# Double-buffered discard output for the ScalarE degree count, with a self-wait on its completion semaphore, in a raw-Bass pre-norm graph layer

A Trainium2 kernel in raw Bass, reviewed for correctness before it was run.

## The reference

~~~python
import numpy as np
import jax
import jax.numpy as jnp
def _softmax(x, axis=-1):
    return jax.nn.softmax(x, axis=axis)
def _gelu(x):
    return jax.nn.gelu(x, approximate=True)
def _silu(x):
    return jax.nn.silu(x)
def _sigmoid(x):
    return jax.nn.sigmoid(x)
def _layernorm(x, axis=-1, eps=1e-05):
    m = jnp.mean(x, axis=axis, keepdims=True)
    v = jnp.var(x, axis=axis, keepdims=True)
    return (x - m) / jnp.sqrt(v + eps)
def _scatter_add(tgt, idx, src, axis=0):
    return tgt.at[idx].add(src)
def _segment_sum(src, seg, n):
    return jax.ops.segment_sum(src, seg, n)
kernel_name = 'mk_adj_preln_d1_adj_r2_907318'
def setup_inputs(seed: int=0):
    np.random.seed(seed)
    _w = jnp.asarray
    def _rec_inputs():
        import jax
        import jax.numpy as jnp
        _gk = jax.random.key(seed)
        x = -0.0002928 + 1 * jax.random.normal(jax.random.fold_in(_gk, 1), (8192, 256), jnp.float32)
        _w = (1.0 + jnp.arange(8192, dtype=jnp.float32)) ** (-0.5)
        _w = _w / _w.mean()
        _pij = jnp.clip(0.000244141 * _w[:, None] * _w[None, :], 0.0, 1.0)
        _a = jax.random.uniform(jax.random.fold_in(_gk, 2), (8192, 8192)) < _pij
        adj = _a.astype(jnp.int32)
        return (x, adj)
    x, adj = _rec_inputs()
    def _L0_gnn_setup():
        import jax, jax.numpy as jnp
        import numpy as np
        N, D_IN, D_OUT = (4096, 256, 256)
        key = jax.random.key(seed)
        ks = jax.random.split(key, 8)
        scale_in = 1.0 / np.sqrt(D_IN)
        scale_cat = 1.0 / np.sqrt(2 * D_OUT)
        return {'x': jax.random.normal(ks[0], (N, D_IN), dtype=jnp.float32), 'adj': jax.random.randint(ks[1], (N, N), 0, 2, dtype=jnp.int32), 'W_self': jax.random.uniform(ks[2], (D_IN, D_OUT), jnp.float32, -scale_in, scale_in), 'b_self': jax.random.uniform(ks[3], (D_OUT,), jnp.float32, -scale_in, scale_in), 'W_nb': jax.random.uniform(ks[4], (D_IN, D_OUT), jnp.float32, -scale_in, scale_in), 'b_nb': jax.random.uniform(ks[5], (D_OUT,), jnp.float32, -scale_in, scale_in), 'W_comb': jax.random.uniform(ks[6], (2 * D_OUT, D_OUT), jnp.float32, -scale_cat, scale_cat), 'b_comb': jax.random.uniform(ks[7], (D_OUT,), jnp.float32, -scale_cat, scale_cat)}
    _L0_gnn_all = _L0_gnn_setup()
    _L0_gnn_in = {k: v for k, v in _L0_gnn_all.items() if k in ('W_self', 'b_self', 'W_nb', 'b_nb', 'W_comb', 'b_comb')}
    del _L0_gnn_all
    return {'x': x, 'adj': adj, 'L0_gnn_W_self': _L0_gnn_in['W_self'], 'L0_gnn_b_self': _L0_gnn_in['b_self'], 'L0_gnn_W_nb': _L0_gnn_in['W_nb'], 'L0_gnn_b_nb': _L0_gnn_in['b_nb'], 'L0_gnn_W_comb': _L0_gnn_in['W_comb'], 'L0_gnn_b_comb': _L0_gnn_in['b_comb']}
def reference(x, adj, L0_gnn_W_self, L0_gnn_b_self, L0_gnn_W_nb, L0_gnn_b_nb, L0_gnn_W_comb, L0_gnn_b_comb):
    import jax
    import jax.numpy as jnp
    def _L0_gnn_ref(x, adj, W_self, b_self, W_nb, b_nb, W_comb, b_comb):
        import jax, jax.numpy as jnp
        import numpy as np
        N, D_IN, D_OUT = (4096, 256, 256)
        mask = (adj > 0).astype(x.dtype)
        deg = jnp.sum(mask, axis=1, keepdims=True)
        agg = mask @ x / jnp.maximum(deg, 1.0)
        self_f = x @ W_self + b_self
        nb_f = agg @ W_nb + b_nb
        combined = jnp.concatenate([self_f, nb_f], axis=-1)
        out = combined @ W_comb + b_comb
        return jax.nn.relu(out)
    h = jnp.maximum(_layernorm(x, axis=-1), 0.0)
    x = x + _L0_gnn_ref(h, adj, L0_gnn_W_self, L0_gnn_b_self, L0_gnn_W_nb, L0_gnn_b_nb, L0_gnn_W_comb, L0_gnn_b_comb)
    return x
_drawn_inputs = setup_inputs
def setup_inputs(seed=0):
    import zlib
    import numpy as np
    out = dict(_drawn_inputs(seed))
    spreads = {}
    factors = {'L0_gnn_b_self': 5.996, 'L0_gnn_b_nb': 5.291, 'L0_gnn_b_comb': 3.152}
    for name, (base, spread) in spreads.items():
        noise = np.random.default_rng([zlib.crc32(name.encode()), seed]).standard_normal(out[name].shape)
        drawn = base * np.exp(spread * noise) if base else spread * noise
        out[name] = jnp.asarray(drawn.astype(out[name].dtype))
    for name, factor in factors.items():
        out[name] = (out[name] * factor).astype(out[name].dtype)
    return out
~~~

## The kernel before

This version failed with a data race:

~~~text
RaceCondition: Single-core race (core 0)
WRITE(counted) without proper synchronization with prior op WRITE(counted) which is Activation instruction #62, but this WRITE is only synchronized with Activation instructions through #60.
Prior Instruction I-1371 : ACT Activation wait:S[masked]>=16 out=[dt.uint8@counted_set:[[2048, 128], [1, 2048]], dt.float32@deg_part_set+15:[[32, 128], [1, 1]]] in=[dt.uint8@mask_set+6144:[[8192, 128], [1, 2048]], 0, 1, 0] func=ActivationFunctionType.Copy  update:S[counted_rows]++1
Current Instruction I-1373 : ACT Activation wait:S[masked]>=17 out=[dt.uint8@counted_set:[[2048, 128], [1, 2048]], dt.float32@deg_part_set+16:[[32, 128], [1, 1]]] in=[dt.uint8@mask_set:[[8192, 128], [1, 2048]], 0, 1, 0] func=ActivationFunctionType.Copy  update:S[counted_rows]++1
~~~

~~~python
from contextlib import ExitStack
import concourse.bass as bass
from concourse import mybir
F32 = mybir.dt.float32
F16 = mybir.dt.float16
FP8 = mybir.dt.float8e4
I32 = mybir.dt.int32
U32 = mybir.dt.uint32
U8 = mybir.dt.uint8
ALU = mybir.AluOpType
ACT = mybir.ActivationFunctionType
P = 128
QUAD = 4
LANE = P // QUAD
SUB = 4
SCALE = 2.0 ** 11
ONE_BYTE = 64
EDGE = 2.0
EPS = 1e-5
STAGES = 4
MASKS = 4
XRING = 4
DONE = 16
def graph_layer(nc, x, adj, w_self, b_self, w_nb, b_nb, w_comb, b_comb, out):
    N, D = x.shape
    HALVES = D // P
    SPAN = N // QUAD
    WORDS = SPAN // SUB
    CHUNKS = SPAN // (LANE * SUB)
    ROWS = N // CHUNKS
    GROUPS = ROWS // LANE
    TILES = N // P
    PAIRS = (CHUNKS - 2) // 2
    assert D == 2 * P and ROWS == 512 and GROUPS == 16 and CHUNKS % 2 == 0
    assert GROUPS % STAGES == 0 and GROUPS % MASKS == 0 and CHUNKS % XRING == 0
    adj_v = adj.rearrange("(a c l s) (b f) -> a c l s b f", a=QUAD, c=CHUNKS, l=LANE, s=SUB, b=QUAD)
    x_v = x.rearrange("(a c l s) d -> a c l (s d)", a=QUAD, c=CHUNKS, l=LANE, s=SUB)
    out_v = out.rearrange("(a c l s) d -> a c l (s d)", a=QUAD, c=CHUNKS, l=LANE, s=SUB)
    with ExitStack() as ctx:
        def sb(name, shape, dt):
            return ctx.enter_context(nc.sbuf_tensor(name, shape, dt))
        def sem(name):
            return ctx.enter_context(nc.semaphore(name))
        mask_t = sb("mask_t", [P, 2, CHUNKS, GROUPS, LANE], U32)
        h16 = sb("h16", [P, 2, TILES, D], F16)
        stage = sb("stage", [P, STAGES, SPAN], I32)
        mask = sb("mask", [P, MASKS, SPAN], U8)
        counted = sb("counted", [P, SPAN], U8)
        x_again = sb("x_again", [P, 2, SUB, D], F32)
        sum_t = sb("sum_t", [P, HALVES, ROWS], F32)
        h_t = sb("h_t", [P, HALVES, ROWS], F32)
        w1 = sb("w1", [P, HALVES, D], F32)
        w2 = sb("w2", [P, HALVES, D], F32)
        c_row = sb("c_row", [P, D], F32)
        ident16 = sb("ident16", [P, P], F16)
        fold = sb("fold", [P, QUAD, P], F16)
        layer = sb("layer", [P, 2, D], F32)
        deg_part = sb("deg_part", [P, 2, GROUPS], F32)
        deg16 = sb("deg16", [P, GROUPS], F16)
        deg = sb("deg", [P, SUB], F32)
        rdeg = sb("rdeg", [P, SUB], F32)
        spare = mask_t[:, 1, :, :, :].rearrange("p c g l -> p (c g l)").bitcast(F32)
        cursor = [0]
        def early(n):
            cursor[0] += n
            assert cursor[0] <= CHUNKS * ROWS
            return spare[:, cursor[0] - n:cursor[0]]
        x_ring = early(XRING * SUB * D).rearrange("p (e s d) -> p e s d", e=XRING, s=SUB)
        ws = early(HALVES * D).rearrange("p (h n) -> p h n", h=HALVES)
        wn = early(HALVES * D).rearrange("p (h n) -> p h n", h=HALVES)
        wc = early(2 * HALVES * D).rearrange("p (h n) -> p h n", h=2 * HALVES)
        ws_t = early(HALVES * D).rearrange("p (m k) -> p m k", m=HALVES)
        wn_t = early(HALVES * D).rearrange("p (m k) -> p m k", m=HALVES)
        ident = early(P)
        ones = early(P)
        b_cols = early(2 * HALVES)
        b_wide = early(2 * HALVES * P).rearrange("p (h m) -> p h m", h=2 * HALVES)
        bc_row = layer[:, 0, :]
        stats = early(2 * SUB * 6).rearrange("p (e s k) -> p e s k", e=2, s=SUB)
        mean_var = early(2 * SUB * 2).rearrange("p (e s k) -> p e s k", e=2, s=SUB)
        var_s = early(2 * SUB).rearrange("p (e s) -> p e s", e=2)
        rstd = early(2 * SUB).rearrange("p (e s) -> p e s", e=2)
        power = early(SUB)
        banks = [ctx.enter_context(nc.psum_tensor(f"bank{n}", [P, ROWS], F32)) for n in range(8)]
        sum_ps = [banks[0:2], banks[2:4]]
        h_ps = banks[4:6]
        out_ps = [b[:, :].rearrange("p (w n) -> p w n", w=2) for b in banks[6:8]]
        stage_full = [sem(f"stage_full{n}") for n in range(STAGES)]
        masked = sem("masked")
        transposed = sem("transposed")
        counted_rows = sem("counted_rows")
        x_full = [sem(f"x_full{n}") for n in range(XRING)]
        stats_done = sem("stats_done")
        aggr_done = sem("aggr_done")
        var_ready = sem("var_ready")
        rstd_ready = sem("rstd_ready")
        normed = sem("normed")
        clipped = sem("clipped")
        high_ready = sem("high_ready")
        low_ready = sem("low_ready")
        w_loaded = sem("w_loaded")
        zeroed = sem("zeroed")
        ident_ready = sem("ident_ready")
        fold_ready = sem("fold_ready")
        wide_ready = sem("wide_ready")
        w_turned = sem("w_turned")
        wt_ready = sem("wt_ready")
        w_product = sem("w_product")
        w_ready = sem("w_ready")
        main_done = sem("main_done")
        sum_copied = sem("sum_copied")
        h_turned = sem("h_turned")
        h_copied = sem("h_copied")
        deg16_ready = sem("deg16_ready")
        deg_summed = sem("deg_summed")
        deg_clamped = sem("deg_clamped")
        rdeg_ready = sem("rdeg_ready")
        projected = sem("projected")
        out_read = sem("out_read")
        added = sem("added")
        x_again_full = [sem(f"x_again_full{n}") for n in range(2)]
        out_ready = sem("out_ready")
        stored = sem("stored")
        block = ctx.enter_context(nc.Block())
        def mask_words(n_slot):
            return mask[:, n_slot, :].bitcast(U32)
        @block.sync
        def _(sp):
            def load_group(s, g):
                sub, a = divmod(g, QUAD)
                for q in range(QUAD):
                    sp.dma_start(stage[LANE * q:LANE * (q + 1), g % STAGES, :],
                                 adj_v[a, s, :, sub, q, :]).then_inc(stage_full[g % STAGES], DONE)
            def load_x(dst, s, q, signal):
                sp.dma_start(dst[LANE * q:LANE * (q + 1), :], x_v[q, s, :, :]).then_inc(signal, DONE)
            for e in range(CHUNKS):
                if e >= XRING:
                    sp.wait_ge(low_ready, e - XRING + 1)
                for q in range(QUAD):
                    load_x(x_ring[:, e % XRING, :, :].rearrange("p s d -> p (s d)"), e, q, x_full[e % XRING])
                if e >= STAGES:
                    sp.wait_ge(masked, e - STAGES + 1)
                load_group(0, e)
            def load_chunk(s, g0, g1):
                for g in range(g0, g1):
                    sp.wait_ge(masked, s * GROUPS + (g - STAGES + 1))
                    load_group(s, g)
            def reload_x(s, parity, first=False):
                if not first:
                    sp.wait_ge(stored, (s - 1) * (QUAD * DONE))
                for q in range(QUAD):
                    load_x(x_again[:, parity, :, :].rearrange("p s d -> p (s d)"), s, q, x_again_full[parity])
            def store(s, parity):
                sp.wait_ge(out_ready, s * SUB + SUB)
                for q in range(QUAD):
                    sp.dma_start(out_v[q, s, :, :],
                                 x_again[LANE * q:LANE * (q + 1), parity, :, :].rearrange("p s d -> p (s d)")
                                 ).then_inc(stored, DONE)
            load_chunk(1, 0, GROUPS)
            reload_x(0, 0, first=True)
            reload_x(1, 1, first=True)
            with sp.Fori(0, PAIRS) as k:
                for par in range(2):
                    s = k * 2 + (2 + par)
                    load_chunk(s, 0, GROUPS)
                    store(k * 2 + par, par)
                    reload_x(k * 2 + (2 + par), par)
            store(CHUNKS - 2, 0)
            store(CHUNKS - 1, 1)
            sp.wait_ge(stored, CHUNKS * QUAD * DONE)
        @block.gpsimd
        def _(pool):
            pool.memset(ident, 0.0).then_inc(zeroed, 1)
            pool.memset(ones, 1.0).then_inc(zeroed, 1)
            pool.memset(power, -0.5).then_inc(zeroed, 1)
            pool.memset(fold[:, :, :], 0.0).then_inc(zeroed, 1)
            pool.wait_ge(zeroed, 4)
            pool.affine_select(out=ident, in_=ident, compare_op=ALU.not_equal, fill=1.0, base=0,
                               pattern=[[-1, P]], channel_multiplier=1).then_inc(ident_ready, 1)
            def rstd_of(e, slot):
                pool.wait_ge(aggr_done, (e + 1) * SUB)
                pool.tensor_scalar(var_s[:, slot, :], mean_var[:, slot, :, 1], EPS, SCALE ** -2,
                                   ALU.add, ALU.mult).then_inc(var_ready, 1)
                pool.wait_ge(var_ready, e + 1)
                pool.tensor_tensor(rstd[:, slot, :], var_s[:, slot, :], power, ALU.pow).then_inc(rstd_ready, 1)
            def remainder(e, slot, tiles):
                pool.wait_ge(high_ready, e + 1)
                pool.tensor_tensor(h16[:, 1, tiles, :], x_ring[:, slot, :, :], h16[:, 0, tiles, :],
                                   ALU.subtract).then_inc(low_ready, 1)
            rstd_of(0, 0)
            for e in range(CHUNKS):
                if e + 1 < CHUNKS:
                    rstd_of(e + 1, (e + 1) % 2)
                remainder(e, e % XRING, slice(SUB * e, SUB * (e + 1)))
        @block.scalar
        def _(act):
            act.dma_start(wc, w_comb.rearrange("(h p) n -> p h n", p=P)).then_inc(w_loaded, DONE)
            act.dma_start(ws, w_self.rearrange("(h p) n -> p h n", p=P)).then_inc(w_loaded, DONE)
            act.dma_start(wn, w_nb.rearrange("(h p) n -> p h n", p=P)).then_inc(w_loaded, DONE)
            act.dma_start(bc_row, b_comb.rearrange("(a n) -> a n", a=1).partition_broadcast(P)).then_inc(w_loaded, DONE)
            act.dma_start(b_cols[:, 0:HALVES], b_self.rearrange("(h p) -> p h", p=P),
                          allow_slow_non_contiguous=True).then_inc(w_loaded, DONE)
            act.dma_start(b_cols[:, HALVES:2 * HALVES], b_nb.rearrange("(h p) -> p h", p=P),
                          allow_slow_non_contiguous=True).then_inc(w_loaded, DONE)
            act.wait_ge(w_loaded, 6 * DONE)
            act.wait_ge(zeroed, 4)
            for j in range(2 * HALVES):
                act.activation(b_wide[:, j, :], ones, ACT.Copy, scale=b_cols[:, j:j + 1]).then_inc(wide_ready, 1)
            act.wait_ge(w_turned, 1)
            act.activation(ws_t.rearrange("p m k -> p (m k)"), banks[4][:, :], ACT.Copy).then_inc(wt_ready, 1)
            act.activation(wn_t.rearrange("p m k -> p (m k)"), banks[5][:, :], ACT.Copy).then_inc(wt_ready, 1)
            act.wait_ge(w_product, 1)
            act.activation(w1[:, :, :].rearrange("p h n -> p (h n)"), banks[6][:, :], ACT.Copy).then_inc(w_ready, 1)
            act.activation(w2[:, :, :].rearrange("p h n -> p (h n)"), banks[7][:, :], ACT.Copy).then_inc(w_ready, 1)
            def count(s, g, parity):
                act.wait_ge(masked, s * GROUPS + (g + 1))
                act.activation(counted[:, :], mask[:, g % MASKS, :], ACT.Copy,
                               accum_out=deg_part[:, parity, g:g + 1]).then_inc(counted_rows, 1)
            for e in range(CHUNKS):
                act.wait_ge(normed, SUB * (e + 1))
                act.activation(x_ring[:, e % XRING, :, :], x_ring[:, e % XRING, :, :], ACT.Relu).then_inc(clipped, 1)
                act.wait_ge(clipped, e + 1)
                act.activation(h16[:, 0, SUB * e:SUB * (e + 1), :], x_ring[:, e % XRING, :, :],
                               ACT.Copy).then_inc(high_ready, 1)
                count(0, e, 0)
            def chunk_counts(s, parity, wait):
                if wait:
                    act.wait_ge(deg16_ready, s - 1)
                for g in range(GROUPS):
                    count(s, g, parity)
            def drain(s, parity, first=False):
                act.wait_ge(main_done, s + 1)
                if not first:
                    act.wait_ge(projected, s * SUB)
                for half in range(HALVES):
                    act.activation(sum_t[:, half, :], sum_ps[parity][half][:, :], ACT.Copy).then_inc(sum_copied, 1)
                act.wait_ge(h_turned, s + 1)
                for half in range(HALVES):
                    act.activation(h_t[:, half, :], h_ps[half][:, :], ACT.Copy).then_inc(h_copied, 1)
            chunk_counts(1, 1, False)
            drain(0, 0, first=True)
            chunk_counts(2, 0, True)
            with act.Fori(0, PAIRS - 1) as k:
                for par in range(2):
                    drain(k * 2 + (1 + par), 1 - par)
                    chunk_counts(k * 2 + (3 + par), 1 - par, True)
            drain(CHUNKS - 3, 1)
            chunk_counts(CHUNKS - 1, 1, True)
            drain(CHUNKS - 2, 0)
            drain(CHUNKS - 1, 1)
        @block.tensor
        def _(pe):
            pe.wait_ge(w_loaded, 6 * DONE)
            pe.wait_ge(ident_ready, 2)
            for w, bank in ((ws, banks[4]), (wn, banks[5])):
                for m in range(HALVES):
                    for kk in range(HALVES):
                        at = m * D + kk * P
                        mm = pe.transpose(bank[:, at:at + P], w[:, kk, m * P:(m + 1) * P], ident)
            mm.then_inc(w_turned, 1)
            pe.wait_ge(wt_ready, 2)
            for n, (w_t, bank) in enumerate(((ws_t, banks[6]), (wn_t, banks[7]))):
                for kk in range(HALVES):
                    for m in range(HALVES):
                        pe.matmul(bank[:, kk * D:(kk + 1) * D], w_t[:, m, kk * P:(kk + 1) * P],
                                  wc[:, n * HALVES + m, :], start=(m == 0), stop=(m == HALVES - 1))
            pe.wait_ge(wide_ready, 2 * HALVES)
            for m in range(2 * HALVES):
                mm = pe.matmul(banks[3][:, 0:D], b_wide[:, m, :], wc[:, m, :],
                               start=(m == 0), stop=(m == 2 * HALVES - 1))
            mm.then_inc(w_product, 1)
            def sum_step(parity, e, sub):
                words = mask_t[:, parity, e, :, :].rearrange("p g l -> p (g l)").bitcast(FP8)
                rhs = words.rearrange("p (i s) -> p i s", s=SUB)[:, :, sub]
                for half in range(HALVES):
                    for part in range(2):
                        mm = pe.matmul(sum_ps[parity][half][:, :],
                                       h16[:, part, SUB * e + sub, half * P:(half + 1) * P], rhs,
                                       start=(e == 0 and sub == 0 and part == 0),
                                       stop=(e == CHUNKS - 1 and sub == SUB - 1 and part == 1))
                return mm
            def turn_h(s, first=False):
                if not first:
                    pe.wait_ge(h_copied, s * HALVES)
                for half in range(HALVES):
                    for sub in range(SUB):
                        for part in range(2):
                            lhs = h16[:, part, bass.ds(s * SUB + sub, 1), half * P:(half + 1) * P]
                            mm = pe.matmul(h_ps[half][:, sub * P:(sub + 1) * P],
                                           lhs.rearrange("p o d -> p (o d)"), ident16[:, :],
                                           start=(part == 0), stop=(part == 1))
                mm.then_inc(h_turned, 1)
            def sum_degrees(s, parity, first=False):
                pe.wait_ge(sum_copied, s * HALVES + HALVES)
                if first:
                    pe.wait_ge(fold_ready, QUAD * QUAD)
                pe.wait_ge(deg16_ready, s + 1)
                for a in range(QUAD):
                    mm = pe.matmul(sum_ps[parity][0][:, 0:SUB], fold[:, a, :], deg16[:, a:GROUPS:QUAD],
                                   start=(a == 0), stop=(a == QUAD - 1))
                mm.then_inc(deg_summed, 1)
            def project(s, sub, first=False):
                if sub == 0:
                    pe.wait_ge(h_copied, s * HALVES + HALVES)
                if not (first and sub < 2):
                    pe.wait_ge(out_read, s * SUB + (sub - 1))
                rows = slice(sub * P, (sub + 1) * P)
                for n, (src, w) in enumerate(((h_t, w1), (sum_t, w2))):
                    for half in range(HALVES):
                        mm = pe.matmul(out_ps[sub % 2][:, n, :], src[:, half, rows], w[:, half, :],
                                       start=(half == 0), stop=(half == HALVES - 1))
                mm.then_inc(projected, 1)
            def chunk(s, parity, before=None, first=False):
                pe.wait_ge(transposed, s * GROUPS + GROUPS)
                if first:
                    pe.wait_ge(w_ready, 3)
                elif before is not None:
                    pe.wait_ge(rdeg_ready, s - 1)
                if before is not None:
                    turn_h(before, first)
                for e in range(CHUNKS):
                    if before is None:
                        pe.wait_ge(low_ready, e + 1)
                    for sub in range(SUB):
                        mm = sum_step(parity, e, sub)
                        if before is None:
                            continue
                        at = e * SUB + sub
                        if at == 7:
                            sum_degrees(before, 1 - parity, first)
                        if at in (11, 19, 27, 35):
                            project(before, (at - 11) // 8, first)
                mm.then_inc(main_done, 1)
            chunk(0, 0)
            chunk(1, 1, before=0, first=True)
            with pe.Fori(0, PAIRS) as k:
                for par in range(2):
                    chunk(k * 2 + (2 + par), par, before=k * 2 + (1 + par))
            last = CHUNKS - 1
            turn_h(last)
            sum_degrees(last, last % 2)
            for sub in range(SUB):
                project(last, sub)
        @block.vector
        def _(dve):
            def form_mask(s, g):
                dve.wait_ge(stage_full[g % STAGES],
                            (s * (GROUPS // STAGES) + (g // STAGES + 1)) * (QUAD * DONE))
                if not (isinstance(s, int) and s == 0 and g < MASKS):
                    dve.wait_ge(counted_rows, s * GROUPS + (g - MASKS + 1))
                    dve.wait_ge(transposed, s * GROUPS + (g - MASKS + 1))
                dve.tensor_scalar(mask[:, g % MASKS, :], stage[:, g % STAGES, :], 0.0, float(ONE_BYTE),
                                  ALU.is_gt, ALU.mult).then_inc(masked, 1)
            def turn_mask(s, g, parity):
                dve.wait_ge(masked, s * GROUPS + (g + 1))
                src = mask_words(g % MASKS).rearrange("p (c l) -> p c l", l=LANE)
                dve.transpose(mask_t[:, parity, :, g, :], src).then_inc(transposed, 1)
            def stats_of(e):
                dve.wait_ge(x_full[e % XRING], (e // XRING + 1) * QUAD * DONE)
                for sub in range(SUB):
                    dve.bn_stats(stats[:, e % 2, sub, :], x_ring[:, e % XRING, sub, :]).then_inc(stats_done, 1)
                dve.wait_ge(stats_done, (e + 1) * SUB)
                if e >= 2:
                    dve.wait_ge(rstd_ready, e - 1)
                for sub in range(SUB):
                    dve.bn_aggr(mean_var[:, e % 2, sub, :], stats[:, e % 2, sub, :]).then_inc(aggr_done, 1)
            def normalise(e):
                dve.wait_ge(rstd_ready, e + 1)
                for sub in range(SUB):
                    t = x_ring[:, e % XRING, sub, :]
                    dve.tensor_scalar(t, t, mean_var[:, e % 2, sub, 0:1], rstd[:, e % 2, sub:sub + 1],
                                      ALU.subtract, ALU.mult).then_inc(normed, 1)
            def pack(s, parity, first=False):
                dve.wait_ge(counted_rows, s * GROUPS + GROUPS)
                if not first:
                    dve.wait_ge(deg_summed, s)
                dve.tensor_scalar(deg16[:, :], deg_part[:, parity, :], 1.0 / ONE_BYTE, None, ALU.mult).then_inc(deg16_ready, 1)
            def invert_degrees(s, parity):
                dve.wait_ge(deg_summed, s + 1)
                dve.tensor_scalar(deg[:, :], sum_ps[parity][0][:, 0:SUB], 1.0, EDGE * SCALE, ALU.max, ALU.mult
                                  ).then_inc(deg_clamped, 1)
                dve.wait_ge(deg_clamped, s + 1)
                dve.reciprocal(rdeg[:, :], deg[:, :]).then_inc(rdeg_ready, 1)
            def finish(pair, parity, sub):
                s = pair * 2 + parity
                dve.wait_ge(projected, s * SUB + (sub + 1))
                if sub == 0:
                    dve.wait_ge(rdeg_ready, s + 1)
                    dve.wait_ge(x_again_full[parity], (pair + 1) * (QUAD * DONE))
                y = layer[:, sub % 2, :]
                xa = x_again[:, parity, sub, :]
                dve.scalar_tensor_tensor(y, out_ps[sub % 2][:, 1, :], rdeg[:, sub:sub + 1], c_row[:, :],
                                         ALU.mult, ALU.add).then_inc(added, 1)
                dve.wait_ge(added, s * SUB + (sub + 1))
                dve.scalar_tensor_tensor(y, out_ps[sub % 2][:, 0, :], 1.0 / SCALE, y,
                                         ALU.mult, ALU.add).then_inc(out_read, 1)
                dve.wait_ge(out_read, s * SUB + (sub + 1))
                dve.scalar_tensor_tensor(xa, y, 0.0, xa, ALU.max, ALU.add).then_inc(out_ready, 1)
            dve.wait_ge(ident_ready, 1)
            dve.tensor_copy(ident16[:, :], ident).then_inc(ident_ready, 1)
            for q in range(QUAD):
                rows = slice(LANE * q, LANE * (q + 1))
                for a in range(QUAD):
                    dve.tensor_copy(fold[rows, a, LANE * a:LANE * (a + 1)], ident[rows, rows]
                                    ).then_inc(fold_ready, 1)
            for e in range(CHUNKS):
                stats_of(e)
                form_mask(0, e)
                normalise(e)
                turn_mask(0, e, 0)
            dve.wait_ge(w_product, 1)
            dve.tensor_tensor(c_row[:, :], banks[3][:, 0:D], bc_row, ALU.add).then_inc(w_ready, 1)
            for g in range(GROUPS):
                form_mask(1, g)
                if g == 0:
                    dve.wait_ge(low_ready, CHUNKS)
                    dve.wait_ge(w_ready, 3)
                else:
                    turn_mask(1, g - 1, 1)
            turn_mask(1, GROUPS - 1, 1)
            pack(0, 0, first=True)
            with dve.Fori(1, PAIRS + 1) as k:
                for par in range(2):
                    s = k * 2 + par
                    for g in range(GROUPS):
                        form_mask(s, g)
                        if g == 0:
                            dve.wait_ge(main_done, s - 1)
                        else:
                            turn_mask(s, g - 1, par)
                        if g == 3:
                            invert_degrees(s - 2, par)
                            pack(s - 1, 1 - par)
                        if g in (5, 7, 9, 11):
                            finish(k - 1, par, (g - 5) // 2)
                    turn_mask(s, GROUPS - 1, par)
            last = CHUNKS - 1
            invert_degrees(last - 1, 0)
            pack(last, 1)
            for sub in range(SUB):
                finish(last // 2, 0, sub)
            invert_degrees(last, 1)
            for sub in range(SUB):
                finish(last // 2, 1, sub)
_INS = ["x", "adj", "L0_gnn_W_self", "L0_gnn_b_self", "L0_gnn_W_nb", "L0_gnn_b_nb", "L0_gnn_W_comb", "L0_gnn_b_comb"]
def kernel(**inputs):
    import numpy as np
    import concourse.bacc as bacc
    from concourse.bass_utils import run_bass_kernel_spmd
    nc = bacc.Bacc("TRN2", target_bir_lowering=False, num_devices=1)
    arrays, args = {}, []
    for name in _INS:
        a = np.ascontiguousarray(inputs[name])
        arrays[f"in_{name}_dram"] = a
        args.append(nc.dram_tensor(f"in_{name}_dram", a.shape, mybir.dt.from_np(a.dtype), kind="ExternalInput").ap())
    shape = arrays["in_x_dram"].shape
    out = nc.dram_tensor("out_0_dram", shape, F32, kind="ExternalOutput").ap()
    graph_layer(nc, *args, out)
    r = run_bass_kernel_spmd(nc, [arrays], core_ids=[0])
    return r.results[0]["out_0_dram"]
~~~

## The change

The kernel computes a fused layernorm, ReLU, masked-mean aggregation and two projections over an 8192-node graph, with hand-written semaphores between five engines. ScalarE counts edges by copying each mask group into a throwaway tile while `accum_out` collects the row sums. The change gives that throwaway tile two slots, chosen by `g % 2`. Each count now waits until the count two places earlier has completed, so writes to one slot are ordered while neighbouring counts may still overlap.

~~~diff
--- before.py
+++ after.py
@@ -44,9 +44,9 @@
         mask_t = sb("mask_t", [P, 2, CHUNKS, GROUPS, LANE], U32)
         h16 = sb("h16", [P, 2, TILES, D], F16)
         stage = sb("stage", [P, STAGES, SPAN], I32)
         mask = sb("mask", [P, MASKS, SPAN], U8)
-        counted = sb("counted", [P, SPAN], U8)
+        counted = sb("counted", [P, 2, SPAN], U8)
         x_again = sb("x_again", [P, 2, SUB, D], F32)
         sum_t = sb("sum_t", [P, HALVES, ROWS], F32)
         h_t = sb("h_t", [P, HALVES, ROWS], F32)
         w1 = sb("w1", [P, HALVES, D], F32)
@@ -213,9 +213,11 @@
             act.activation(w1[:, :, :].rearrange("p h n -> p (h n)"), banks[6][:, :], ACT.Copy).then_inc(w_ready, 1)
             act.activation(w2[:, :, :].rearrange("p h n -> p (h n)"), banks[7][:, :], ACT.Copy).then_inc(w_ready, 1)
             def count(s, g, parity):
                 act.wait_ge(masked, s * GROUPS + (g + 1))
-                act.activation(counted[:, :], mask[:, g % MASKS, :], ACT.Copy,
+                if not (isinstance(s, int) and s == 0 and g < 2):
+                    act.wait_ge(counted_rows, s * GROUPS + (g - 1))
+                act.activation(counted[:, g % 2, :], mask[:, g % MASKS, :], ACT.Copy,
                                accum_out=deg_part[:, parity, g:g + 1]).then_inc(counted_rows, 1)
             for e in range(CHUNKS):
                 act.wait_ge(normed, SUB * (e + 1))
                 act.activation(x_ring[:, e % XRING, :, :], x_ring[:, e % XRING, :, :], ACT.Relu).then_inc(clipped, 1)
~~~

## The check

The check is the build for the chip, then a run in the instruction-level simulator with its race detector on. The run must end, and the outputs must be finite and agree with the reference within bounds. The ways it can end:

A. it passes
B. a data race: two accesses to the same memory (SBUF, PSUM or DRAM) that nothing orders, a PSUM bank conflict among them
C. a semaphore race: a wait that different increments can meet, or an increment or clear that is not ordered with a wait and can change what the wait sees
D. deadlock or hang: instructions wait on each other for ever, whether the build finds the cycle, the simulator stops, or the run times out
E. NaN or inf turns up in an output or on the way
F. wrong values: finite, but they differ from the reference by more than the check allows
G. a read of memory that was never written or still holds another tile's data, or an access out of bounds
H. the build refuses the kernel: no space, an operand or instruction that the hardware rules do not allow, or a check of the builder such as low-precision accumulation
I. the chip stops the program with an error

## The review, before the run

**Changed code**
- Number the counts n = 16s + g. GROUPS is even, so slot `g % 2` was last written by count n-2.
- The new wait is `counted_rows >= s * GROUPS + (g - 1)`, which is n-1. Only ScalarE increments this semaphore, once per count and in order, so n-1 means counts 0 to n-2 have finished.
- At the old failing place (s=1, g=0) the wait is 15, so count 14 is done; count 15 uses the other slot. The skipped cases s=0, g=0 and 1 are first uses.
- No deadlock: at the wait n counts have been issued and only n-1 are needed.
- `counted` is never read.
- SBUF grows by 2048 bytes to about 201,150 per partition, against the roughly 208 KiB the Trainium skill's SBUF page gives as usable.

**Count neighbours**
- `deg_part`: count(s) overwrites what pack(s-2) read. `act.wait_ge(deg16_ready, s - 1)` covers it, because pack(s-2) raises the semaphore to s-1.
- `mask`: form_mask(n) waits for both `counted_rows` and `transposed` at n-3, so index n-4 has been consumed by both readers.
- `deg16`: pack(s) waits `deg_summed >= s`, after the PE read of s-1.

**Early buffers aliased on `mask_t` parity 1**
- The first overwrite is turn_mask(1, 0), after `low_ready >= 16` and `w_ready >= 3`.
- `low_ready` closes x_ring, stats, mean_var and rstd through DVE, ACT and Pool.
- `w_product` closes ws, wn, wc, b_wide and the transposed weights, and PE's reads of ident.

**PSUM banks**
- Banks 0-3: chunk(s) waits `rdeg_ready >= s-1`. That follows invert(s-2), which follows sum_degrees(s-2), which waited for `sum_copied`. Bank 3's bias product is read before `w_ready` reaches 3.
- Banks 4-5: turn_h waits `h_copied >= 2s`.
- Banks 6-7: project waits `out_read >= 4s+sub-1`, so the tile two back is finished. `out_read` is on the last reader of that bank.
- Groups sharing a bank run one after another, so a later start flag cannot break an open sum.

**DVE self-ordering**
- In `finish`, `added` and `out_read` separate the three steps. Slot sub%2 of `layer` is reused two tiles later, behind the intervening waits.
- `deg` and `rdeg` are ordered by `deg_clamped` and `rdeg_ready`.

**ScalarE drains**
- `sum_t` and `h_t` are rewritten only after `projected >= 4s`. The drain sequence is 0, 1-12 in the loop, then 13, 14, 15, with the right parities.

**DMA**
- `stage` slots reload after `masked >= n-3`. `stage_full` reaches 64 per group, and only one group per slot is in flight.
- reload_x(s) waits `stored >= 64(s-1)`, exactly all stores issued so far. Each `x_again_full` ends at 512, matching pair 7. The final `stored` wait is 1024, equal to 16 chunks × 64.

**Progress**
- DVE trip s needs counts of s-1 until g=4. ScalarE runs counts(s-1), drain(s-2), counts(s).
- drain(s-2) needs turn_h(s-2) at the start of chunk(s-1), which needs mask s-1, invert(s-3) and drain(s-3). No cycle closes. The tail supplies invert 14, pack 15, finish 14, invert 15 and finish 15.

**Layout and numerics**
- Byte 64 is 2.0 in fp8e4, and `EDGE * SCALE` removes it. Node order is (q, chunk, l, sub) on both matmul operands, in `fold` and in `out_v`.
- Partial degrees are at most 2048, exact in fp16. The high and low fp16 parts keep about 22 bits. Degree zero is clamped to 1.

**Least trust**
The Fori bodies deserve the least trust: the earlier run stopped as chunk 1's counts began, so they have not run. The U32 `dve.transpose` must also move raw bits: 0x40404040 needs 25 significant bits and would not survive fp32 conversion. It is a plain 4-byte move between equal dtypes, so raw bits are expected.

A 0.73, B 0.10, C 0.03, D 0.04, E 0.01, F 0.05, G 0.01, H 0.02, I 0.01

Forecast: A.

## The result

The version passed the check.

## Why

The earlier run names the only known fault. Its second write is tied to `S[masked]>=17` and `deg_part_set+16`, which is `count(1, 0)`. Its first write, at `deg_part_set+15`, is `count(0, 15)`. Both wrote the single tile `counted`, and program order on ScalarE did not count as ordering.

**Why the first chunk was clean before.** Between two counts of chunk 0 stands `act.wait_ge(clipped, e + 1)`. The relu it waits for comes after the previous count in ScalarE's order, so that count was covered. This fits the message: ordered through #60, the last relu, while the last count is #62. Two counts first follow each other directly at the start of chunk 1.

**Why it holds now.** Number the counts n = 16s + g.
- Count n waits for `act.wait_ge(counted_rows, s * GROUPS + (g - 1))`, that is n-1 increments. Only `count` increments that semaphore, once each, so counts 0 to n-2 are done.
- `counted[:, g % 2, :]` was last written by count n-2, also across chunks, since 16 is even.
- At the old failing place n = 16: the wait is 15, count 14 is done, and count 15 uses the other slot.
- The skipped waits are n = 0 and 1, the first use of each slot. Inside `Fori`, `s` is not an int, so the wait is always issued.
- ScalarE has already issued n counts when it needs n-1, so the wait cannot block for ever.

**Both halves are needed.** The existing wait on `masked` reaches back less far: `form_mask` waits for `counted_rows` at n-3, which covers counts to n-4. Two slots without the new wait would leave count 17 unordered with count 15. One slot with the new wait would leave count n-1 unordered from chunk 1 on. A wait one lower, `g - 2`, would cover only to n-3 and miss the slot's last writer. These variants are not run; they are derived from the waits.

**The rest of the pipeline.** The earlier run stopped at the start of chunk 1's counts, so this run is the evidence for what follows:
- `deg_part` is reused behind `act.wait_ge(deg16_ready, s - 1)`.
- `mask_t` is refilled behind `dve.wait_ge(main_done, s - 1)`.
- The `sum_ps` banks are restarted behind `pe.wait_ge(rdeg_ready, s - 1)`.
- `x_again` is reloaded behind `sp.wait_ge(stored, (s - 1) * (QUAD * DONE))`, which equals all stores issued so far.
- The buffers laid over the second half of `mask_t` are released by `low_ready` and `w_ready` before the first `turn_mask(1, 0, 1)`.

**Numbers.** The byte 64 read as fp8 is 2.0, and `EDGE * SCALE` removes it with the variance scaling. Partial degrees are at most 2048, which fp16 holds exactly. `h16` keeps a high and a low fp16 part.

**Not settled.** The pass gives no error margin and no timing, so whether two slots are faster than one slot with a full wait is unknown. No run isolates the slot change from the wait.

## On a chip

The pass does not show that the chip's VectorE transpose moves the U32 words of packed mask bytes bit for bit; the code depends on it, and nothing shown measures a 4-byte VectorE transpose on silicon. The ordering of the `counted` writes rests on a completion semaphore attached to the activation itself, which the Trainium skill's PSUM page describes as firing on completion of the instruction.

## The review in hindsight

The forecast was right. The deciding step was to number the counts across chunks and compare two distances: the wait covers counts to n-2, and the slot's last writer is n-2. It then put real numbers in at the old failing place ("the wait is 15, so count 14 is done; count 15 uses the other slot"). It also closed the semaphore question by noting that only ScalarE increments `counted_rows`, once per count.

It did not stop at the changed lines. It went on to the loop bodies that the failed run had not reached, and to the overlaid buffers, banks and DMA totals.

One gap is small. It did not say why chunk 0 had been clean before, and although it noted for `mask` that `form_mask` reaches back to n-4, it did not apply that to the order of the `counted` writes. That would have shown that both the second slot and the new wait are needed. The U32 transpose was left as "raw bits are expected", an assumption rather than a line of code; it proved harmless in the simulator.

## What to carry to other kernels

A tile that nobody reads can still race: consecutive writes to it from one engine other than PE need an order, and the race detector refused ScalarE's with program order alone. When slots are added, compare two distances: how far back the slot's last writer lies, and how far back the wait proves completion, including across the chunk boundary. Check too whether waits placed there for other reasons had been hiding the hazard in an earlier phase, as the `clipped` wait did in chunk 0.
